# A change to a kernel

A Trainium2 kernel in raw Bass. Each change is traced through the code before it is run; then its result is given, and at the end why.

## The inputs

From the reference program:

~~~python
kernel_name = 'mk_adaln_d2_jaxref_r4_f5d11f'
~~~

The reference program's inputs, by name, type and shape:

~~~text
L0_attn_x: float32 [8, 512, 256]
L0_attn_norm_w: float32 [256]
L0_attn_Wq: float32 [256, 256]
L0_attn_Wk: float32 [256, 256]
L0_attn_Wv: float32 [256, 256]
L0_attn_Wqf: float32 [16, 16]
L0_attn_Wkf: float32 [16, 16]
L0_attn_Wout: float32 [512, 256]
L0_ffn_W_r: float32 [256, 256]
L0_ffn_W_k: float32 [256, 256]
L0_ffn_W_v: float32 [256, 256]
L0_ffn_mu_r: float32 [256]
L0_ffn_mu_k: float32 [256]
L0_c: float32 [8, 256]
L0_wmod: float32 [256, 1536]
L1_attn_w_qkv: float32 [256, 768]
L1_attn_w_proj: float32 [256, 256]
L1_attn_b_proj: float32 [256]
L1_ffn_w1_w: float32 [1024, 256]
L1_ffn_w1_s: float32 [1024]
L1_ffn_w2_w: float32 [1024, 256]
L1_ffn_w2_s: float32 [1024]
L1_ffn_h1_w: float32 [1024, 1024]
L1_ffn_h1_s: float32 [1024]
L1_ffn_h2_w: float32 [1024, 1024]
L1_ffn_h2_s: float32 [1024]
L1_ffn_w3_w: float32 [256, 1024]
L1_ffn_w3_s: float32 [256]
L1_c: float32 [8, 256]
L1_wmod: float32 [256, 1536]
~~~

## The kernel

This version passes the check below. Parts that the changes do not touch are left out, as marked.

~~~python
from contextlib import ExitStack
from dataclasses import dataclass
import numpy as np
import concourse.bass as bass
from concourse import mybir
F32 = mybir.dt.float32
F32R = mybir.dt.float32r
ALU = mybir.AluOpType
ACT = mybir.ActivationFunctionType
AX = mybir.AxisListType
P = 128
B = 8
S = 512
D = 256
NT = S // P
ND = D // P
NH = 16
HD = D // NH
# ... lines 19 to 22 left out
NHID = HID // P
NMOD = 6
# ... lines 25 to 32 left out
R = 32
class Fill:
    def __init__(self, slot, nth, full, free):
        self.slot, self.nth, self.full, self.free, self.before = slot, nth, full, free, []
def tally(order, *names):
    count = {}
    for step in order:
        if step[0] in names:
# ... lines 41 to 54 left out
ATT_WIDTH = (512, 512, 256)
# ... lines 56 to 59 left out
class Layer:
    sync: object
    gpsimd: object
    vector: object
    scalar: object
    tensor: object
    signals: dict
class Kept:
    def __init__(self, nc, ctx):
        def sb(name, shape, dt=F32):
            return ctx.enter_context(nc.sbuf_tensor("c_" + name, shape, dt))
# ... lines 71 to 78 left out
        self.modT = sb("modT", [P, (NMOD + 1) * ND, B])
        self.flag = sb("flag", [1, 2], mybir.dt.int32)
# ... lines 81 to 86 left out
        self.room = {slot: self.ps[:, banks[0]] if len(banks) == 1 else self.ps[:, banks[0]:banks[-1] + 1] for slot, banks in ROOMS.items()}
        self.filled = {slot: ctx.enter_context(nc.semaphore(f"{slot}_full")) for slot in ROOMS}
# ... lines 89 to 94 stand in the diff
PROBS = 4
XR = 3
# ... lines 97 to 105 stand in the diff
    if step[0] == "lin":
        return (2.6, 2.6, 1.7)[step[2]]
    if step[0] == "win":
        return (2.9, 1.5)[step[2]]
    return HOLD0.get(step[0], 0.0)
def needs_layer0(step):
# ... lines 112 to 114 left out
    if name == "stats":
        return [(("last", b - XR, 1), 9.0)]
# ... lines 117 to 123 stand in the diff
        return [(("norm", b), 6.0)]
    if name == "qk":
        return [(("hT", b, 1), 1.4), (("rms", b), 0.5), (("again", QUADS * b - 1), 0.5), (("tk", QUADS * b - 1), 0.5)]
# ... lines 127 to 140 left out
    if name == "lh":
        return [(("lv", n, 2), 1.5)]
    if name == "win":
        return [(("again", n), 1.4)]
    if name == "wv":
# ... lines 146 to 157 stand in the diff
    if name == "out":
        return [(("turn", b, i), 1.4) for i in range(4)] + [(("xg", b), 5.5)]
# ... lines 160 to 166 stand in the diff
        nth = 2 * b + step[2]
# ... lines 168 to 180 stand in the diff
def order_layer0():
    chains = [[] for _ in CHAINS0]
    def queue(i, *steps):
        for step in steps:
# ... lines 185 to 201 stand in the diff
    def slot_for(step):
        name = step[0]
        if name in ("wm", "lin", "win"):
# ... lines 205 to 210 left out
    def ready(step):
# ... lines 212 to 219 left out
        if slot and not (step[0] in ("lv", "wv") and step[2]):
            at = max(at, free[slot])
        if step[0] in ("lin", "win") and len(ring) >= PROBS:
# ... lines 223 to 241 left out
        if step[0] in ("lin", "win"):
# ... lines 243 to 246 left out
def first_layer(nc, ctx, room_ctx, kept, plan, fills, x_in_dram, norm_w, Wq, Wk, Wv, Wqf, Wkf, Wout, W_r, W_k, W_v, mu_r, mu_k, c, wmod, x_mid, next_weights, rope):
# ... lines 248 to 251 left out
    def sb(name, shape, dt=F32):
        return room_ctx.enter_context(nc.sbuf_tensor("a_" + name, shape, dt))
    def sem(name):
        return ctx.enter_context(nc.semaphore("a_" + name))
# ... lines 256 to 260 left out
    ident = identr[:].bitcast(F32)
    bandr = sb("bandr", [P, 512], F32R)
    wqk = sb("wqk", [P, ND, 2 * D])
    wv = sb("wv", [P, ND, D])
# ... lines 265 to 270 left out
    hg = sb("hg", [P, 2, D])
    h = sb("h", [P, NT, D])
    sq = sb("sq", [P, D])
    hT = sb("hT", [P, ND, S])
# ... lines 275 to 280 left out
    raw_next = [sb(f"raw_next{i}", [P, HID]) for i in range(2)]
    staged = [sb(f"staged{i}", [P, 512]) for i in range(2)]
# ... lines 283 to 288 stand in the diff
    wrT = sb("wrT", [P, ND, D])
    wkT = sb("wkT", [P, ND, D])
# ... lines 291 to 293 left out
    modT = sb("modT", [P, NMOD * ND, B])
    ga = sb("ga", [P, D])
    gb = sb("gb", [P, D])
    x = sb("x", [P, XR, NT, D])
    stats = sb("stats", [P, 2, NT, 6])
# ... lines 299 to 304 left out
    xT = sb("xT", [P, ND, S + 2])
# ... lines 306 to 328 left out
    s_setup = sem("dve_setup_step")
    s_ready = sem("weights_ready")
# ... lines 331 to 336 stand in the diff
    w_placed = [sem(f"staged{i}_placed") for i in range(2)]
    lows_zero = sem("low_bits_zeroed")
    low_ready = sem("low_bits_reduced")
    next_x = sem("next_x_loaded")
    x_in = [sem(f"x{i}_loaded") for i in range(XR)]
    dve_step = sem("dve_own_result")
# ... lines 343 to 349 stand in the diff
    sumsq_ready = sem("sumsq_ready")
# ... lines 351 to 358 left out
    pv_done = sem("value_products_done")
    x1_ready = sem("x_after_attention_ready")
# ... lines 361 to 364 left out
    rg_ready = sem("gated_r_ready")
    ka_ready = sem("squared_k_ready")
    x_done = sem("x_half_done")
    x_sent = sem("x_half_sent")
    x_v = x_in_dram.rearrange("b (t p) d -> b p t d", p=P)
    out_v = x_mid.rearrange("b (t p) d -> b p t d", p=P)
    rows = "(k p) n -> p k n"
# ... lines 372 to 375 left out
    def sync(sp):
        sp.dma_start(x[:, 0], x_v[0]).then_inc(x_in[0], 16)
        sp.dma_start(wm, wmod.rearrange(rows, p=P)).then_inc(s_wm, 16)
        for dst, src in ((wqk[:, :, 0:D], Wq.rearrange(rows, p=P)), (wqk[:, :, D:2 * D], Wk.rearrange(rows, p=P)),
                         (wv[:], Wv.rearrange(rows, p=P)), (raw[:, 0], W_r.rearrange(rows, p=P)), (raw[:, 1], W_k.rearrange(rows, p=P)),
                         (raw[:, 2], W_v.rearrange(rows, p=P)), (wout[:], Wout.rearrange(rows, p=P))):
            sp.dma_start(dst, src).then_inc(s_w, 16)
        sp.wait_ge(s_diag, 1)
        for i, w in enumerate((Wqf, Wkf)):
            for e in range(4):
                sp.dma_start(blocks[e * R:e * R + HD, i, e * R:e * R + HD], w).then_inc(s_blocks, 16)
        for b in range(1, XR):
            sp.dma_start(x[:, b], x_v[b]).then_inc(x_in[b], 16)
        for k in range(ND):
            sp.dma_start(cT_next[:, k, :], c_next[:, k * P:(k + 1) * P].rearrange("b p -> p b"), allow_slow_non_contiguous=True).then_inc(next_loaded, 16)
            sp.dma_start(wm_next[k], wmod_next[k * P:(k + 1) * P, :]).then_inc(next_loaded, 16)
        for dst, src in ((kept.s12[:, 0], w1_s), (kept.s12[:, 1], w2_s), (kept.s12[:, 2], h1_s), (kept.s12[:, 3], h2_s),
                         (kept.s3b[:, 0], w3_s), (kept.s3b[:, 1], b_proj)):
            sp.dma_start(dst, src.rearrange("(k p) -> p k", p=P), allow_slow_non_contiguous=True).then_inc(next_loaded, 16)
        def load(i):
            name, m, r = CHUNKS[i]
            w = weight[name]
            if r == 1:
                sp.dma_start(raw_next[i % 2][:], w[m * P:(m + 1) * P, :]).then_inc(raw_loaded[i % 2], 16)
# ... lines 400 to 405 stand in the diff
                         (kept.cossin[:, 0], rope[0].rearrange("(t p) d -> p t d", p=P)),
                         (kept.cossin[:, 1], rope[1].rearrange("(t p) d -> p t d", p=P))):
            sp.dma_start(dst, src).then_inc(rest_loaded, 16)
        def run(step):
            name, b = step[:2]
            if name == "wt":
# ... lines 412 to 414 left out
                sp.wait_ge(w_staged, nth + 1)
                if name == "w3":
                    to = kept.turned[name].rearrange("p (k n) -> p k n", n=D)[:, 4 * half:4 * half + 4, m * P:(m + 1) * P]
                else:
                    to = kept.turned[name][:, HID * m + 512 * half:HID * m + 512 * half + 512].rearrange("p (k n) -> p k n", n=P)
                sp.dma_start(to, staged[nth % 2][:].rearrange("p (k n) -> p k n", n=P)).then_inc(w_placed[nth % 2], 16)
# ... lines 421 to 426 stand in the diff
                sp.dma_start(out_v[b, :, 2 * half:2 * half + 2], x[:, b % XR, 2 * half:2 * half + 2]).then_inc(x_sent, 16)
                if half and b + XR < B:
                    sp.wait_ge(x_sent, 32 * (b + 1))
                    sp.dma_start(x[:, b % XR], x_v[b + XR]).then_inc(x_in[b % XR], 16)
                if half and b == 3:
                    for i in range(3):
                        sp.dma_start(kept.x[:, i], out_v[i]).then_inc(next_x, 16)
        return run
    def gpsimd(pool):
# ... lines 436 to 474 left out
        def run(step):
# ... lines 476 to 480 left out
            elif name == "qk" and b and step[2] == 0:
                u = fills["again", QUADS * b - 1]
                pool.wait_ge(filled[u.slot], u.full)
                nc.gpsimd.memset(nat[:, :, 0, :, HD:HD + 1], 0.0).then_inc(spare_zero, 1)
# ... lines 485 to 491 stand in the diff
                link(nc.gpsimd.tensor_tensor(h[:], h[:], ga[:].unsqueeze(1).broadcast_to([P, NT, D]), ALU.mult))
                nc.gpsimd.tensor_tensor(x[:, b % XR], x[:, b % XR], h[:], ALU.add).then_inc(xg_ready, 1)
            elif name == "lin":
# ... lines 495 to 518 left out
    def vector(dve):
# ... lines 520 to 555 left out
        def arrive(step):
            u = fills[step]
            dve.wait_ge(filled[u.slot], u.full)
            return room[u.slot], freed[u.slot]
# ... lines 560 to 568 left out
        def divide(step, lin):
            here, free = arrive(step)
            g = step[1] % QUADS
            turn = step[1] % 2
# ... lines 573 to 576 left out
            src = here.rearrange("p (t h v) -> p t h v", t=NT, v=R)
# ... lines 578 to 592 left out
        def run(step):
# ... lines 594 to 603 left out
            elif name == "flag":
# ... lines 605 to 608 left out
                nc.vector.tensor_scalar(kept.flag[:, 0:1], lowT[:, 0:1], 0.0, None, ALU.is_gt).then_inc(free, 1)
            elif name == "mod":
                here, free = arrive(step)
                dve.wait_ge(next_loaded, 16 * (2 * ND + 6))
                nc.vector.tensor_copy(kept.modT[:, 0:NMOD * ND].rearrange("p v b -> p (v b)"), here[:, 0:NMOD * ND * B]).then_inc(free, 1)
                u = fills[step]
                dve.wait_ge(freed[u.slot], u.free)
                modulation_setup(nc, dve, link, kept.modT, sgn, mag)
# ... lines 617 to 622 stand in the diff
                dve.wait_ge(x_in[b % XR], 16 * (b // XR + 1))
# ... lines 624 to 630 stand in the diff
                    ins = nc.vector.scalar_tensor_tensor(h[:, t], x[:, b % XR, t], meanvar[:, 0, t, 0:1], hg[:, 0], ALU.subtract, ALU.mult)
                link(ins)
                dve.wait_ge(rstd_ready[0], b + 1)
                for t in range(NT):
                    nc.vector.scalar_tensor_tensor(h[:, t], h[:, t], rstd[:, 0, t:t + 1], hg[:, 1], ALU.mult, ALU.add).then_inc(h_ready, 1)
# ... lines 636 to 638 left out
            elif name == "v":
# ... lines 640 to 642 left out
                if b >= 2 and i == 0:
                    z = QUADS * (b - 1) - 1
                    dve.wait_ge(pv_done, max(summed["lv", z, 2], summed["wv", z, 1]))
                dve.wait_ge(rstd_ready[1], b + 1)
                nc.vector.tensor_tensor(va[:, b % 2, tiles, :, 0:HD], here.rearrange("p (t h d) -> p t h d", t=2, d=HD),
                                        rstd[:, 1, tiles].unsqueeze(2).unsqueeze(3).broadcast_to([P, 2, NH, HD]), ALU.mult).then_inc(va_ready, 1)
                dve.wait_ge(va_ready, 2 * b + i + 1)
                dve.sem_inc(free, 1)
# ... lines 651 to 669 left out
            elif name == "out":
# ... lines 671 to 675 left out
                dve.wait_ge(x1_ready, 2 * b + i + 1)
                dve.sem_inc(free, 1)
# ... lines 678 to 684 left out
            elif name == "xT" and step[2]:
                dve.wait_ge(xT_ready, 2 * b + 2)
                for i in range(2):
# ... lines 688 to 690 left out
                    for k in range(ND):
                        nc.vector.scalar_tensor_tensor(mix[:, i, k], xT[:, k, 1:S + 1], mu[:, i, k:k + 1], mix[:, i, k], ALU.mult, ALU.add).then_inc(mix_ready, 1)
            elif name == "r":
                i = step[2]
# ... lines 695 to 701 stand in the diff
                link(nc.vector.tensor_scalar(ka[:, step[2]], here, 0.0, None, ALU.max))
                dve.sem_inc(free, 1)
                nc.vector.tensor_tensor(ka[:, step[2]], ka[:, step[2]], ka[:, step[2]], ALU.mult).then_inc(ka_ready, 1)
            elif name == "last":
                i = step[2]
                tiles = slice(2 * i, 2 * i + 2)
                dve.wait_ge(rg_ready, 2 * b + i + 1)
                free = gated(step, rg[:, tiles], x[:, b % XR, tiles], x_done)
                dve.wait_ge(x_done, 2 * b + i + 1)
                dve.sem_inc(free, 1)
        return run
    def scalar(act):
        for k in range(ND):
            act.dma_start(cT[:, k, :], c[:, k * P:(k + 1) * P].rearrange("b p -> p b"), allow_slow_non_contiguous=True).then_inc(s_c, 16)
        for dst, src in ((normw[:], norm_w), (mu[:, 0], mu_r), (mu[:, 1], mu_k)):
            act.dma_start(dst, src.rearrange("(k p) -> p k", p=P), allow_slow_non_contiguous=True).then_inc(s_small, 16)
# ... lines 718 to 720 left out
        def arrive(step):
            u = fills[step]
            act.wait_ge(filled[u.slot], u.full)
            return room[u.slot], freed[u.slot]
        def weights_room(step):
            nth = weighted[step]
            if nth > PROBS:
                old = ("lv" if step_of[nth - PROBS][0] == "lin" else "wv",) + step_of[nth - PROBS][1:]
                act.wait_ge(pv_done, summed[old])
            return probs[:, nth % PROBS]
        step_of = {nth: step for step, nth in weighted.items()}
        def run(step):
# ... lines 733 to 736 left out
            elif name == "wt":
                here, free = arrive(step)
                nth = 2 * b + step[2]
                if nth >= 2:
                    act.wait_ge(w_placed[nth % 2], 16 * (nth // 2))
                nc.scalar.copy(staged[nth % 2][:], here).then_inc(w_staged, 1)
                act.wait_ge(w_staged, nth + 1)
# ... lines 744 to 764 stand in the diff
                if b:
                    act.wait_ge(var_ready[1], b)
# ... lines 767 to 772 left out
                act.sem_inc(sumsq_ready, 1)
            elif name == "hT":
                here, free = arrive(step)
                k = step[2]
                nc.scalar.copy(hT[:, k], here).then_inc(hT_ready, 1)
                act.wait_ge(hT_ready, 2 * b + k + 1)
                act.sem_inc(free, 1)
# ... lines 780 to 817 left out
            elif name in ("lv", "wv") and step[2] == (2 if name == "lv" else 1):
                lin = name == "lv"
# ... lines 820 to 847 left out
    def tensor(pe):
# ... lines 849 to 871 left out
        def take(step):
            u = fills[step]
            for last in u.before:
                pe.wait_ge(freed[last.slot], last.free)
            return room[u.slot], filled[u.slot]
# ... lines 877 to 881 left out
        def gate_rows(step, which):
            here, full_sem = take(step)
            for i, v in enumerate(which):
                for k in range(ND):
                    ins = nc.tensor.transpose(here[:, i * D + k * P:i * D + (k + 1) * P],
                                              modT[:, v * ND + k, step[1]:step[1] + 1].broadcast_to([P, P]), ident)
            ins.then_inc(full_sem, 1)
# ... lines 889 to 908 left out
        def turn_quad(step):
# ... lines 910 to 918 left out
            for t in range(NT):
                src = natk(t) if name == "tk" else natq(t)
# ... lines 921 to 958 left out
        def values(step):
# ... lines 960 to 968 left out
            for at, (kb, o, *_) in enumerate(ATT_FILLS[j] if name == "lv" else WIN_FILLS[j]):
                if name == "lv":
                    q, pitch, first = S - kb * P, ATT_WIDTH[j], o
                elif j:
                    q, pitch, first = 192, 192, 0
                else:
                    q, pitch, first = ((192, 192, 0), (192, 192, 768), (P, P, 1536))[at]
# ... lines 976 to 980 left out
        def heads_back(step):
            here, full_sem = take(step)
            lin = step[0] == "lh"
# ... lines 984 to 1004 left out
        def feed(step):
# ... lines 1006 to 1017 left out
            src, w = (mix[:, 0], wrT) if name == "r" else (ka, wvT)
# ... lines 1019 to 1023 left out
        def turn_weights(step):
            here, full_sem = take(step)
# ... lines 1026 to 1033 left out
        def modulate_next(step):
            here, full_sem = take(step)
            pe.wait_ge(next_silu, 1)
            for j in range(NMOD * ND):
# ... lines 1038 to 1043 stand in the diff
            nc.tensor.transpose(here[0:1, 0:P], low[:, 0:1], ident).then_inc(full_sem, 1)
        def run(step):
            name = step[0]
            if name == "wt":
                turn_weights(step)
            elif name == "mod":
                modulate_next(step)
            elif name == "flag":
# ... lines 1052 to 1061 stand in the diff
                turn_norm(step, xn, xn_ready)
            elif name in ("qk", "v"):
# ... lines 1064 to 1078 left out
            elif name == "turn":
                turn_result(step)
            elif name == "out":
                project_out(step)
# ... lines 1083 to 1094 stand in the diff
        return [(("norm", b), 2.0)]
    if name == "proj":
        t = step[2]
        return [(("hT", b), 2.0)] + ([(("proj", b, t - 2), 2.6)] if t >= 2 else [])
# ... lines 1099 to 1120 left out
        half, i = step[2:]
        return [(("xT", b), 3.5)] if i == 0 and half == 0 else [(("up", b, half, i - 2), 3.0)]
    if name in ("h1", "h2"):
        half, i, j = step[2:]
# ... lines 1125 to 1132 left out
def weave(clock, done, chains):
    chains = [list(chain) for chain in chains if chain]
    out = []
    ahead = {x for chain in chains for x in chain}
    def ready(x):
        layer, step = x
# ... lines 1139 to 1155 left out
def maxima(b, g):
    return [("max", b, g, j) for j in range(len(MAX_FILLS))] + [("again", b, g)]
def order_layer1(tail):
# ... lines 1159 to 1161 left out
    def window(*chains, beside=()):
        nonlocal clock
        clock, steps = weave(clock, done, [there(chain) for chain in chains] + [list(beside)])
        o.extend(steps)
    def hidden(b, half):
        return [(name, b, half, i, j) for name in ("h1", "h2") for i in range(4) for j in range(2)]
# ... lines 1168 to 1172 left out
    window([("stats", 0), ("norm", 0)] + projected(0) + [x for g in range(QUADS) for x in maxima(0, g)],
           weighted(0, 0) + [("heads", 0, 1)] + weighted(0, 2), [("ga", 0), ("stats", 1)], beside=[(0, step) for step in tail])
    window([("norm", 1), ("heads", 0, 3), ("turn", 0, 0), ("turn", 0, 1), ("out", 0, 0), ("out", 0, 1), ("xT", 0)], projected(1) + maxima(1, 0) + maxima(1, 1))
# ... lines 1176 to 1182 stand in the diff
    o += [(1, ("last", B - 1, 1, t)) for t in range(2)]
    assert len(set(o)) == len(o)
# ... lines 1185 to 1202 left out
def both_orders():
    first, slots, _ = order_layer0()
    cut = max(i for i, step in enumerate(first) if step[0] in ("lv", "lh", "wv", "wh", "wt", "flag")) + 1
    return [(0, step) for step in first[:cut]] + order_layer1(first[cut:]), slots
def fills_of(plan, slots):
    fills, users = ({}, {}), [[] for _ in range(8)]
    nth, full, free = ({slot: 0 for slot in ROOMS} for _ in range(3))
    for layer, step in plan:
# ... lines 1211 to 1217 stand in the diff
        free[slot] += 2 if name == "proj" else 1
        fill = fills[layer][step] = Fill(slot, nth[slot], full[slot], free[slot])
# ... lines 1220 to 1225 left out
def second_layer(nc, ctx, room_ctx, kept, plan, both_fills, first, x_mid, out):
    fills = both_fills[1]
    def sb(name, shape, dt=F32):
        return room_ctx.enter_context(nc.sbuf_tensor("b_" + name, shape, dt))
    def sem(name):
        return ctx.enter_context(nc.semaphore("b_" + name))
# ... lines 1232 to 1234 left out
    s12, modT, flag, x = kept.s12, kept.modT, kept.flag, kept.x
    ident = identr[:].bitcast(F32)
    causal = causalr[:].bitcast(F32)
    gates = kept.va[:, 1].rearrange("p t h d -> p (t h d)")
    ga = gates[:, 0:2 * D].rearrange("p (v d) -> p v d", v=2)
    gb = gates[:, 2 * D:3 * D]
    stats = sb("stats", [P, 2, NT, 6])
# ... lines 1242 to 1262 left out
    hT = work[:, 1024:2048].rearrange("p (k s) -> p k s", k=ND)
# ... lines 1264 to 1270 left out
    hn_ready = sem("first_norm_tile_ready")
# ... lines 1272 to 1279 left out
    pv_done = sem("value_products_done")
    ga_ready = sem("attention_gates_ready")
    gb_ready = sem("feed_gate_ready")
    xg_ready = sem("x_plus_bias_ready")
    x1_ready = sem("x_after_attention_ready")
# ... lines 1285 to 1291 left out
    x_done = sem("x_half_done")
    x_sent = sem("x_half_sent")
# ... lines 1294 to 1296 left out
    def attention_over(engine):
        engine.wait_ge(first["pv_done"], (len(ATT_FILLS) + len(WIN_FILLS)) * QUADS * B)
# ... lines 1299 to 1305 left out
    def sync(sp):
        def load_weights(*which):
            for name in which:
                w = {"w1": w1T, "w2": w2T, "h1": h1T, "h2": h2T, "w3": w3T}[name]
                form = "p k n -> p (k n)" if name == "w3" else "p m k n -> p (m k n)"
                sp.dma_start(w[:].bitcast(F32).rearrange(form), kept.turned[name]).then_inc(weights_in[name], 16)
        for i in range(2):
# ... lines 1313 to 1329 stand in the diff
                if half and b == B - 1:
                    sp.wait_ge(x_sent, 32 * B)
        return run
    def gpsimd(pool):
# ... lines 1334 to 1338 left out
        def run(step):
# ... lines 1340 to 1343 left out
                    pool.wait_ge(filled[u.slot], u.full)
                    nc.gpsimd.memset(nat[:, :, 0, :, HD:HD + 1], 0.0).then_inc(spare_zero, 1)
# ... lines 1346 to 1352 stand in the diff
                g, j = step[2:]
                nth = (b * QUADS + g) * 3 + j
# ... lines 1355 to 1369 left out
    def vector(dve):
# ... lines 1371 to 1378 left out
        def arrive(step):
            u = fills[step]
            dve.wait_ge(filled[u.slot], u.full)
            return freed[u.slot]
# ... lines 1383 to 1393 left out
        def rotate(b, t):
# ... lines 1395 to 1397 left out
            src = room[slot_of(("proj", b, t))][:, 0].rearrange("p (h d) -> p h d", d=HD)
# ... lines 1399 to 1427 left out
        def split_input(b, half):
            if half == 0:
                dve.wait_ge(hfull_ready, b + 1)
            for k in range(ND):
                src = hfull[:, k, half * HALF:(half + 1) * HALF]
                link(nc.vector.tensor_copy(h2r[:, k, 0], src))
                nc.vector.tensor_tensor(h2r[:, k, 1], src, h2r[:, k, 0].bitcast(F32), ALU.subtract).then_inc(h2_ready, 1)
        def run(step):
# ... lines 1436 to 1449 left out
            elif name == "heads":
                free = arrive(step)
                src = room["misc"].rearrange("p (t h v) -> p t h v", t=NT, v=R)
# ... lines 1453 to 1470 left out
            elif name == "up":
# ... lines 1472 to 1481 left out
                dve.sem_inc(free, 1)
                nc.vector.tensor_copy(act_a[:, i, 0], z).then_inc(a_high, 1)
            elif name in ("h1", "h2") and step[4]:
                half, i = step[2:4]
                nth = ((b * 2 + half) * 2 + (name == "h2")) * 4 + i
                dst = (act_a if name == "h2" else act_b)[:, 2 * i:2 * i + 2]
                dve.wait_ge(gelu_ready, nth + 1)
                z = full[nth % 2].rearrange("p (m s) -> p m s", m=2)
                link(nc.vector.tensor_copy(dst[:, :, 0], z))
                nc.vector.tensor_tensor(dst[:, :, 1], z, dst[:, :, 0].bitcast(F32), ALU.subtract).then_inc(h_split, 1)
# ... lines 1492 to 1498 stand in the diff
        return run
    def scalar(act):
        attention_over(act)
        def arrive(step):
            u = fills[step]
            act.wait_ge(filled[u.slot], u.full)
            return room[u.slot], freed[u.slot]
        def run(step):
            name, b = step[:2]
            if name == "hT":
# ... lines 1509 to 1513 left out
                act.sem_inc(free, 1)
# ... lines 1515 to 1520 left out
            elif name in ("tq", "tk"):
                here, free = arrive(step)
                t = step[2]
                dst = qT if name == "tq" else kT
# ... lines 1525 to 1528 left out
            elif name == "att":
# ... lines 1530 to 1533 left out
                if nth >= 2:
                    act.wait_ge(pv_done, nth - 1)
# ... lines 1536 to 1541 left out
                act.sem_inc(free, 1)
            elif name == "values" and step[3] == 2:
                u = fills["values", b, step[2], 0]
                act.wait_ge(pv_done, 3 * (b * QUADS + step[2] + 1))
                if b + step[2]:
                    v = fills["heads", b, step[2] - 1] if step[2] else fills["heads", b - 1, QUADS - 1]
                    act.wait_ge(filled[v.slot], v.full)
                nc.scalar.copy(sums, room["acc"]).then_inc(freed[u.slot], 1)
# ... lines 1550 to 1569 stand in the diff
                    ins = nc.scalar.activation(hfull[:, k], here[:, k], ACT.Identity, bias=modT[:, 3 * ND + k, b:b + 1], scale=modT[:, 4 * ND + k, b:b + 1])
                ins.then_inc(hfull_ready, 1)
                act.wait_ge(hfull_ready, b + 1)
                act.sem_inc(free, 1)
# ... lines 1574 to 1580 left out
            elif name in ("h1", "h2") and step[4]:
# ... lines 1582 to 1584 left out
                if name == "h1" and i == 0:
                    act.wait_ge(pv_done, min(3 * QUADS * (b + 1) + 6 * (half + 1), 3 * QUADS * B))
# ... lines 1587 to 1595 left out
    def tensor(pe, before):
# ... lines 1597 to 1600 left out
        def take(step):
            u = fills[step]
            for last in u.before:
                pe.wait_ge(freed[last.slot], last.free)
            return room[u.slot], filled[u.slot]
# ... lines 1606 to 1608 left out
        def program(exact):
# ... lines 1610 to 1627 left out
            def turn_nat(step):
# ... lines 1629 to 1632 left out
                src = natq(t) if name == "tq" else natk(t)
# ... lines 1634 to 1667 left out
            def values(step):
# ... lines 1669 to 1689 left out
            def turn_result(step):
                b, i = step[1:]
                here, full_sem = take(step)
# ... lines 1693 to 1697 left out
            def project_out(step):
                b, i = step[1:]
                here, full_sem = take(step)
                u = fills["turn", b, 1]
                pe.wait_ge(freed[u.slot], u.free)
                for t in range(2):
                    for k in range(ND):
# ... lines 1705 to 1717 stand in the diff
                        pe.wait_ge(first[0], first[1] + k // first[2] + 1)
                    for i in range(2):
                        ins = nc.tensor.matmul(dst, view(w[:, m, k]), view(src[:, k, i]),
                                               start=(k == 0 and i == 0), stop=(k == nk - 1 and i == 1))
                return ins
            def gate_up(step):
                b, half, i = step[1:]
                here, full_sem = take(step)
                first = (h2_ready, (b * 2 + half) * ND, 1) if i == 0 else None
# ... lines 1727 to 1731 left out
            def hidden(step):
                name, b, half, i, j = step
                here, full_sem = take(step) if j == 0 else landing(step[:4] + (0,))
                if b + half + i + j == 0:
                    pe.wait_ge(weights_in[name], 16)
                if name == "h1":
                    first = (a_ready, (b * 2 + half) * NHID, 1) if i + j == 0 else None
                    ins = product(here[:, j * HALF:(j + 1) * HALF], h1T, 2 * i + j, act_a, NHID, first)
                else:
                    first = (h_split, (b * 2 + half) * 8, 2) if i + j == 0 else None
                    ins = product(here[:, j * HALF:(j + 1) * HALF], h2T, 2 * i + j, act_b, NHID, first)
                if j:
                    ins.then_inc(full_sem, 1)
# ... lines 1745 to 1757 left out
            for layer, step in rest:
# ... lines 1759 to 1777 left out
                elif name == "heads":
                    heads_back(step)
                elif name == "turn":
# ... lines 1781 to 1788 stand in the diff
                    hidden(step)
                elif name == "last":
# ... lines 1791 to 1799 left out
def layer1(nc, x_mid, w_qkv, w_proj, b_proj, w1_w, w1_s, w2_w, w2_s, h1_w, h1_s, h2_w, h2_s, w3_w, w3_s, c, wmod, rope, out):
# ... lines 1801 to 1803 left out
    turn = next(i for i, (layer, step) in enumerate(plan) if layer)
    with ExitStack() as ctx:
        kept = Kept(nc, ctx)
# ... lines 1807 to 1857 left out
~~~

## The check

Each version is built for the chip and then run in the instruction-level simulator with its race detector on. The run must end, and the outputs must be finite and agree with the reference within bounds. A version can fail by a data race, a semaphore race, a deadlock, NaN or inf, wrong values, a read of memory that it has not written, or a refusal by the build. The simulator fills memory that was never written with NaN and refuses most reads of bytes that still belong to an earlier tile. The race detector takes semaphore waits and drains, with what follows from them, as order. Queue order serves between TensorE's matmuls and transposes, except in the row-tile case below; on another engine it does not order a compute instruction's write after an earlier compute instruction's read, whatever the distance. It also counts as data races, when nothing orders them, two engines on one PSUM bank and 32-partition quadrant, reads included; two matmuls from different row tiles of one tiling mode into one bank and quadrant; and two Pool instructions in which different Q7 cores both read or both write the same 16 partitions, the cores being counted from each operand's start partition. A wait on an engine's compute instruction covers its earlier compute instructions. Most reads of SBUF or PSUM bytes last written under another tensor's name are refused, padding included.

## Change 1, to the kernel above

~~~diff
--- before.py
+++ after.py
@@ -89,6 +89,10 @@
         self.freed = {slot: ctx.enter_context(nc.semaphore(f"{slot}_free")) for slot in ROOMS}
         self.turned = {name: nc.dram_tensor("turned_" + name, (P, n), F32, kind="Internal").ap()
                        for name, n in (("w1", ND * HID), ("w2", ND * HID), ("h1", NHID * HID), ("h2", NHID * HID), ("w3", NHID * D))}
+        self.gate_rows = [nc.dram_tensor(f"gate_rows{i}", (n * ND * B, P), F32, kind="Internal").ap() for i, n in enumerate((NMOD, NMOD + 1))]
+    def gate_row(self, layer, v, b):
+        rows = self.gate_rows[layer].rearrange("(v k b) d -> v b k d", k=ND, b=B)[v, b]
+        return rows.unsqueeze(0).broadcast_to([P, ND, P])
 ROOMS = {"wide": (0, 1, 2, 3), "acc0": (4,), "acc1": (5,), "m0": (6,), "m1": (7,), "low": (0, 1), "high": (2, 3), "acc": (4,), "misc": (5,), "f0": (6,), "f1": (7,)}
 ROOM0 = {"wide": (0, 1, 2, 3), "acc0": (4,), "acc1": (5,), "m0": (6,), "m1": (7,)}
 RING = 4
@@ -97,9 +101,9 @@
 WIN_MAX = (((0, 0, 0, 128), (1, 128, 64, 192), (2, 320, 192, 192)), ((3, 0, 320, 192),))
 WIN_FILLS = (((0, 0, 192), (1, 192, 192), (3, 384, 128)), ((2, 0, 192),))
 COST0 = {"hg": 0.45, "ga": 0.25, "gb": 0.25, "hT": 0.45, "qk": 1.75, "v": 1.75, "tq": 0.45, "tk": 0.45, "fold": 0.9, "wm": 1.6, "again": 0.45,
-         "lin": 1.2, "lv": 1.1, "lh": 0.45, "win": 0.95, "wv": 0.9, "wh": 0.45, "turn": 0.45, "out": 3.5, "xT": 0.45, "wt": 0.45, "mod": 5.0, "flag": 0.2, "r": 1.75, "kk": 1.75, "last": 1.75}
+         "lin": 1.2, "lv": 1.1, "lh": 0.45, "win": 0.95, "wv": 0.9, "wh": 0.45, "turn": 0.45, "out": 3.5, "xT": 0.45, "wt": 0.45, "mod": 5.0, "rows": 0.2, "flag": 0.2, "r": 1.75, "kk": 1.75, "last": 1.75}
 HOLD0 = {"hg": 1.2, "ga": 0.9, "gb": 0.9, "hT": 1.2, "qk": 1.4, "v": 1.5, "tq": 1.3, "tk": 1.3, "fold": 1.4, "again": 1.3, "lh": 2.0, "wh": 1.7,
-         "turn": 1.3, "wt": 1.5, "mod": 1.0, "flag": 1.0, "out": 2.4, "xT": 1.4, "r": 1.3, "kk": 1.4, "last": 2.4}
+         "turn": 1.3, "wt": 1.5, "mod": 1.0, "rows": 1.0, "flag": 1.0, "out": 2.4, "xT": 1.4, "r": 1.3, "kk": 1.4, "last": 2.4}
 def hold_layer0(step):
     if step[0] == "wm":
         return (3.4, 1.7)[step[2]]
@@ -117,7 +121,7 @@
     if name == "hg":
         return [(("norm", b - 1), 0.0)]
     if name == "norm":
-        return [(("stats", b), 3.5), (("hg", b), 1.2), (("xg", b - 1), 5.5)]
+        return [(("stats", b), 3.5), (("xg", b - 1), 5.5)] + ([(("hg", 0), 1.2)] if b == 0 else [])
     if name == "hT":
         return [(("norm", b), 4.0)] + [(("v", b - 1, 1), 0.0)]
     if name == "rms":
@@ -146,12 +150,8 @@
         return [(("win", n, step[2]), (6.8, 3.4)[step[2]]), (("v", q, 1), 1.6)]
     if name == "wh":
         return [(("wv", n, 1), 1.5)]
-    if name == "ga":
-        return [(("out", b - 1, 1), 2.5)]
     if name == "xg":
-        return [(("ga", b), 1.0), (("hT", b, 1), 0.0), (("norm", b), 5.5)]
-    if name == "gb":
-        return [(("r", b - 1, 1), 3.5)]
+        return [(("out", b - 1, 1), 6.0), (("hT", b, 1), 0.0), (("norm", b), 5.5), (("rows", 0, 0), 6.0)]
     if name == "turn":
         i = step[2]
         return [((("lh", "wh")[i // 2], QUADS * b + 2 * (i % 2) + 1), 1.8), (("last", b - 1, 1), 2.0)]
@@ -160,7 +160,7 @@
     if name == "xT":
         return [(("out", b, 1), 6.8)]
     if name == "r":
-        return [(("xT", b, 1), 4.2), (("gb", b), 1.0)]
+        return [(("xT", b, 1), 4.2)]
     if name == "kk":
         return [(("xT", b, 1), 6.4)]
     if name == "wt":
@@ -168,13 +168,15 @@
         return ([(("wt", b - 2, 1), 7.0)] if b >= 2 else []) + ([(("wt", (nth - 2) // 2, nth % 2), 4.5)] if nth >= 2 else [])
     if name == "mod":
         return [(("v", 0, 1), 4.0)]
+    if name == "rows":
+        return [(("mod", 0), 12.0)] if step[2] else [(("hT", 0, 1), 0.0)]
     if name == "flag":
         return [(("wt", len(CHUNKS) - 1, 1), 3.5)]
     if name == "last":
         return [(("kk", b, 1), 1.5), (("r", b, 1), 2.5)]
     return []
 CHAINS0 = (("stats", "hg", "norm", "hT", "rms", "qk", "v"), ("tq", "tk", "fold", "wm", "again"), ("lin",), ("lv", "lh"), ("win",), ("wv", "wh"),
-           ("ga", "xg", "gb"), ("turn", "out", "xT", "r", "kk", "last"), ("mod", "wt", "flag"))
+           ("xg",), ("turn", "out", "xT", "r", "kk", "last"), ("mod", "rows", "wt", "flag"))
 AHEAD0 = {"stats": -8.8, "hg": -2.35, "norm": 4.0, "hT": 5.5, "rms": -14.65, "qk": -2.05, "v": -5.55, "tq": -7.25, "tk": -7.35, "fold": -0.15,
           "wm": 0.45, "again": -11.95, "lin": 1.2, "lv": 0.75, "lh": -0.55, "win": -15.7, "wv": 0.7, "wh": 1.75, "ga": -6.35, "xg": 9.85, "gb": 2.35,
           "turn": 5.2, "out": 2.9, "xT": 0.25, "r": 3.85, "kk": 12.55, "last": -8.7}
@@ -185,17 +187,19 @@
             first = QUADS * step[1] if step[0] in CHAINS0[0] + CHAINS0[6] + CHAINS0[7] else step[1]
             chains[i].append((first + AHEAD0[step[0]] + (0.2 * step[2] if len(step) > 2 else 0.0), step))
     for b in range(B):
-        queue(0, ("stats", b), ("hg", b), ("norm", b), ("hT", b, 0), ("hT", b, 1), ("rms", b), *(("qk", b, t) for t in range(NT)), ("v", b, 0), ("v", b, 1))
+        queue(0, ("stats", b), *([("hg", 0)] if b == 0 else []), ("norm", b), ("hT", b, 0), ("hT", b, 1), ("rms", b), *(("qk", b, t) for t in range(NT)), ("v", b, 0), ("v", b, 1))
         for n in range(QUADS * b, QUADS * b + QUADS):
             queue(1, ("tq", n), ("tk", n), ("fold", n), ("wm", n, 0), ("wm", n, 1), ("again", n))
             queue(2, ("lin", n, 0), ("lin", n, 1), ("lin", n, 2))
             queue(3, ("lv", n, 0), ("lv", n, 1), ("lv", n, 2), ("lh", n))
             queue(4, ("win", n, 0), ("win", n, 1))
             queue(5, ("wv", n, 0), ("wv", n, 1), ("wh", n))
-        queue(6, ("ga", b), ("xg", b), ("gb", b))
+        queue(6, ("xg", b))
         queue(7, *(("turn", b, i) for i in (0, 2, 1, 3)), ("out", b, 0), ("out", b, 1), ("xT", b, 0), ("xT", b, 1), ("r", b, 0), ("r", b, 1),
               ("kk", b, 0), ("kk", b, 1), ("last", b, 0), ("last", b, 1))
     chains[8] = [(2.0, ("mod", 0))] + [(2.2 + 0.6 * (2 * i + j), ("wt", i, j)) for i in range(len(CHUNKS)) for j in range(2)] + [(30.0, ("flag", 0))]
+    chains[8].insert(5, (chains[8][4][0], ("rows", 0, 1)))
+    chains[8].insert(0, (-20.0, ("rows", 0, 0)))
     clock, done, order, slots = 0.0, {}, [], {}
     free = {slot: 0.0 for slot in ROOM0}
     ring = []
@@ -283,6 +287,7 @@
     lows = sb("lows", [P, HID])
     low = sb("low", [P, 2])
     lowT = sb("lowT", [1, P])
+    gate_cols = sb("gate_cols", [(NMOD + 1) * ND * B, P])
     cT_next = sb("cT_next", [P, ND, B])
     cS_next = sb("cS_next", [P, ND, B])
     wout = sb("wout", [P, 2 * ND, D])
@@ -331,6 +336,9 @@
     next_loaded = sem("next_modulation_loaded")
     rest_loaded = sem("next_projections_loaded")
     next_silu = sem("next_silu_ready")
+    next_mod_ready = sem("next_modulation_ready")
+    rows_ready = sem("gate_rows_ready")
+    rows_placed = sem("gate_rows_placed")
     raw_loaded = [sem(f"raw_weights{i}_loaded") for i in range(2)]
     w_staged = sem("weights_staged")
     w_checked = sem("low_bits_collected")
@@ -343,7 +351,8 @@
     pool_step = sem("pool_own_result")
     var_ready = [sem(f"var{i}_ready") for i in range(3)]
     rstd_ready = [sem(f"rstd{i}_ready") for i in range(3)]
-    hg_ready = sem("norm_gates_ready")
+    hg_first = sem("first_norm_gates_ready")
+    hg_ready = sem("norm_gates_loaded")
     ga_ready = sem("attention_gate_ready")
     gb_ready = sem("feed_gate_ready")
     h_ready = sem("h_ready")
@@ -400,6 +409,8 @@
             else:
                 sp.dma_start(raw_next[i % 2][:].rearrange("p (m n) -> p m n", m=r),
                              w[m * r * P:(m + 1) * r * P, :].rearrange("(m p) n -> p m n", p=P)).then_inc(raw_loaded[i % 2], 16)
+        def load_gate(dst, v, b, ready):
+            sp.dma_start(dst.rearrange("p (k d) -> p k d", d=P), kept.gate_row(0, v, b)).then_inc(ready, 16)
         load(0)
         load(1)
         for dst, src in ((kept.wqkv[:], w_qkv.rearrange(rows, p=P)), (kept.wproj[:], w_proj.rearrange(rows, p=P)),
@@ -421,6 +432,25 @@
                 if half and i + 2 < len(CHUNKS):
                     sp.wait_ge(w_checked, i + 1)
                     load(i + 2)
+            elif name == "rows":
+                i = step[2]
+                sp.wait_ge(rows_ready, i + 1)
+                sp.dma_start(kept.gate_rows[i], gate_cols[0:(NMOD + i) * ND * B, :]).then_inc(rows_placed, 16)
+                if i == 0:
+                    sp.wait_ge(rows_placed, 16)
+                    load_gate(ga[:], 2, 0, ga_ready)
+                    load_gate(gb[:], 5, 0, gb_ready)
+            elif name == "rms" and b + 1 < B:
+                sp.wait_ge(rows_placed, 16)
+                sp.wait_ge(h_ready, NT * (b + 1))
+                load_gate(hg[:, 0], 1, b + 1, hg_ready)
+                load_gate(hg[:, 1], 0, b + 1, hg_ready)
+            elif name == "xT" and step[2] and b + 1 < B:
+                sp.wait_ge(x1_ready, 2 * (b + 1))
+                load_gate(ga[:], 2, b + 1, ga_ready)
+            elif name == "kk" and step[2] and b + 1 < B:
+                sp.wait_ge(rg_ready, 2 * (b + 1))
+                load_gate(gb[:], 5, b + 1, gb_ready)
             elif name == "last":
                 half = step[2]
                 sp.wait_ge(x_done, 2 * b + half + 1)
@@ -485,7 +515,7 @@
             elif name == "out" and step[2]:
                 power(2, b)
             elif name == "xg":
-                pool.wait_ge(ga_ready, b + 1)
+                pool.wait_ge(ga_ready, 16 * (b + 1))
                 pool.wait_ge(sumsq_ready, b + 1)
                 u = fills["hT", b, 1]
                 pool.wait_ge(filled[u.slot], u.full)
@@ -617,6 +647,7 @@
                 for k in range(ND):
                     link(nc.vector.tensor_scalar(kept.modT[:, NMOD * ND + k], kept.modT[:, 2 * ND + k], kept.s3b[:, 1, k:k + 1], None, ALU.mult))
                     link(nc.vector.tensor_scalar(kept.modT[:, 5 * ND + k], kept.modT[:, 5 * ND + k], kept.s3b[:, 0, k:k + 1], None, ALU.mult))
+                dve.sem_inc(next_mod_ready, 1)
                 link(nc.vector.tensor_scalar(kept.s12[:, 0], kept.s12[:, 0], 0.5, None, ALU.mult))
                 link(nc.vector.tensor_tensor(kept.s12[:, 1], kept.s12[:, 1], kept.s12[:, 0], ALU.mult))
             elif name == "stats":
@@ -624,7 +655,10 @@
                 statistics(0, x[:, b % XR], range(NT))
                 send_variance(0, 0)
             elif name == "norm":
-                dve.wait_ge(hg_ready, b + 1)
+                if b:
+                    dve.wait_ge(hg_ready, 32 * b)
+                else:
+                    dve.wait_ge(hg_first, 1)
                 if b:
                     dve.wait_ge(xg_ready, b)
                 for t in range(NT):
@@ -695,7 +729,7 @@
                 tiles = slice(2 * i, 2 * i + 2)
                 dve.wait_ge(tanh_ready, 2 * b + i + 1)
                 if i == 0:
-                    dve.wait_ge(gb_ready, b + 1)
+                    dve.wait_ge(gb_ready, 16 * (b + 1))
                 nc.vector.scalar_tensor_tensor(rg[:, tiles], rg[:, tiles], 1.0, gb[:].unsqueeze(1).broadcast_to([P, 2, D]), ALU.add, ALU.mult).then_inc(rg_ready, 1)
             elif name == "kk":
                 here, free = arrive(step)
@@ -744,21 +778,17 @@
                 act.sem_inc(free, 1)
             elif name == "hg":
                 here, free = arrive(step)
-                if b:
-                    act.wait_ge(h_ready, NT * b)
-                nc.scalar.copy(hg[:].rearrange("p v d -> p (v d)"), here).then_inc(hg_ready, 1)
-                act.wait_ge(hg_ready, b + 1)
+                nc.scalar.copy(hg[:].rearrange("p v d -> p (v d)"), here).then_inc(hg_first, 1)
+                act.wait_ge(hg_first, 1)
                 act.sem_inc(free, 1)
-            elif name in ("ga", "gb"):
-                here, free = arrive(step)
-                dst, ready = (ga, ga_ready) if name == "ga" else (gb, gb_ready)
-                if b:
-                    if name == "ga":
-                        act.wait_ge(x1_ready, 2 * b)
-                    else:
-                        act.wait_ge(rg_ready, 2 * b)
-                nc.scalar.copy(dst[:], here[:, 0:D]).then_inc(ready, 1)
-                act.wait_ge(ready, b + 1)
+            elif name == "rows":
+                here, free = arrive(step)
+                i = step[2]
+                n = (NMOD + i) * ND * B
+                if i:
+                    act.wait_ge(rows_placed, 16)
+                nc.scalar.copy(gate_cols[0:n], here[0:n, 0:P]).then_inc(rows_ready, 1)
+                act.wait_ge(rows_ready, i + 1)
                 act.sem_inc(free, 1)
             elif name == "norm":
                 act.wait_ge(h_ready, NT * (b + 1))
@@ -1038,6 +1068,13 @@
                 for k in range(ND):
                     ins = nc.tensor.matmul(here[:, j * B:(j + 1) * B], wm_next[k][:, j * P:(j + 1) * P], cS_next[:, k], start=(k == 0), stop=(k == ND - 1))
             ins.then_inc(full_sem, 1)
+        def turn_gates(step):
+            here, full_sem = take(step)
+            i = step[2]
+            if i:
+                pe.wait_ge(next_mod_ready, 1)
+            src = kept.modT if i else modT
+            nc.tensor.transpose(here[0:(NMOD + i) * ND * B, 0:P], src[:].rearrange("p v b -> p (v b)"), ident).then_inc(full_sem, 1)
         def turn_low(step):
             here, full_sem = take(step)
             pe.wait_ge(low_ready, 1)
@@ -1052,10 +1089,8 @@
                 turn_low(step)
             elif name == "hg":
                 gate_rows(step, (1, 0))
-            elif name == "ga":
-                gate_rows(step, (2,))
-            elif name == "gb":
-                gate_rows(step, (5,))
+            elif name == "rows":
+                turn_gates(step)
             elif name == "hT":
                 turn_norm(step, h, h_ready)
             elif name == "xT":
@@ -1083,12 +1118,12 @@
             elif name in ("r", "kk", "last"):
                 feed(step)
         return run
-    return Layer(sync, gpsimd, vector, scalar, tensor, {"pv_done": pv_done, "x_sent": x_sent, "x_done": x_done, "w_placed": w_placed,
+    return Layer(sync, gpsimd, vector, scalar, tensor, {"pv_done": pv_done, "x_sent": x_sent, "x_done": x_done, "w_placed": w_placed, "rows_placed": rows_placed,
                                                         "next_x": next_x, "rest_loaded": rest_loaded})
 HALF = S // 2
 MAX_FILLS = (((3, 0),), ((2, 0), (0, 384)), ((1, 0),))
 COST = {"hT": 0.9, "proj": 2.6, "tq": 0.45, "tk": 0.45, "max": 1.6, "again": 0.45, "att": 1.2, "values": 1.1, "heads": 0.45, "turn": 0.45,
-        "out": 1.75, "xT": 0.9, "ga": 0.45, "gb": 0.25, "split": 0.0, "stats": 0.0, "norm": 0.0, "up": 0.96, "h1": 1.9, "h2": 1.9, "last": 1.9}
+        "out": 1.75, "xT": 0.9, "ga": 0.0, "split": 0.0, "stats": 0.0, "norm": 0.0, "up": 0.96, "h1": 1.9, "h2": 1.9, "last": 1.9}
 def needs(step):
     name, b = step[:2]
     if name in ("hT", "ga"):
@@ -1176,7 +1211,7 @@
     for b in range(B):
         n, m = b + 1, b + 2
         window(weighted(n, 0), [("split", b, 0)] + [("last", b - 1, 1, t) for t in range(2)] + gated_units(b, 0))
-        window([("heads", n, 1)] + maxima(n, 2) + [("ga", n), ("gb", b)] + maxima(n, 3), hidden(b, 0))
+        window([("heads", n, 1)] + maxima(n, 2) + [("ga", n)] + maxima(n, 3), hidden(b, 0))
         window([("stats", m)] + weighted(n, 2), [("split", b, 1)] + [("last", b, 0, t) for t in range(2)] + gated_units(b, 1))
         window([("norm", m), ("heads", n, 3), ("turn", n, 0), ("turn", n, 1), ("out", n, 0), ("out", n, 1), ("xT", n)],
                projected(m) + maxima(m, 0) + maxima(m, 1), hidden(b, 1))
@@ -1211,7 +1246,7 @@
         name = step[0]
         if layer == 0 and (step not in slots or name in ("lv", "wv") and step[2]):
             continue
-        if layer == 1 and (name in ("split", "stats", "norm") or name in ("values", "last") and step[3] or name in ("h1", "h2") and step[4]):
+        if layer == 1 and (name in ("split", "stats", "norm", "ga") or name in ("values", "last") and step[3] or name in ("h1", "h2") and step[4]):
             continue
         slot = slot_of(step) if layer else slots[step]
         full[slot] += name not in ("values", "lv", "wv")
@@ -1313,17 +1348,31 @@
             sp.wait_ge(first["w_placed"][i], 16 * len(CHUNKS))
         attention_over(sp)
         load_weights("w1", "w2", "h1")
+        def load_attention_gates(b):
+            for i, v in enumerate((2, 6)):
+                sp.dma_start(ga[:, i].rearrange("p (k d) -> p k d", d=P), kept.gate_row(1, v, b)).then_inc(ga_ready, 16)
+        def load_feed_gate(b):
+            sp.dma_start(gb.rearrange("p (k d) -> p k d", d=P), kept.gate_row(1, 5, b)).then_inc(gb_ready, 16)
+        sp.wait_ge(first["rows_placed"], 32)
+        load_attention_gates(0)
+        load_feed_gate(0)
         def load_x(b):
             sp.dma_start(x[:, b % 3], x_v[b]).then_inc(x_in[b % 3], 16)
         def run(step):
             name, b = step[:2]
-            if name == "split" and b + step[2] == 0:
-                sp.wait_ge(first["x_sent"], 32 * B)
-                load_weights("h2", "w3")
+            if name == "split" and step[2] == 0:
+                if b == 0:
+                    sp.wait_ge(first["x_sent"], 32 * B)
+                    load_weights("h2", "w3")
+                if b + 1 < B:
+                    sp.wait_ge(x1_ready, 2 * (b + 1))
+                    load_attention_gates(b + 1)
             elif name == "last" and step[3]:
                 half = step[2]
                 sp.wait_ge(x_done, 2 * b + half + 1)
                 sp.dma_start(out_v[b, :, 2 * half:2 * half + 2], x[:, b % 3, 2 * half:2 * half + 2]).then_inc(x_sent, 16)
+                if half and b + 1 < B:
+                    load_feed_gate(b + 1)
                 if half and b + 3 < B:
                     sp.wait_ge(x_sent, 32 * (b + 1))
                     load_x(b + 3)
@@ -1346,7 +1395,7 @@
             elif name == "stats":
                 power(0, b)
             elif name == "ga":
-                pool.wait_ge(ga_ready, b + 1)
+                pool.wait_ge(ga_ready, 32 * (b + 1))
                 xb = x[:, b % 3]
                 nc.gpsimd.tensor_tensor(xb, xb, ga[:, 1:2, :].broadcast_to([P, NT, D]), ALU.add).then_inc(xg_ready, 1)
             elif name == "att":
@@ -1492,7 +1541,7 @@
             elif name == "last" and step[3]:
                 half = step[2]
                 if half == 0:
-                    dve.wait_ge(gb_ready, b + 1)
+                    dve.wait_ge(gb_ready, 16 * (b + 1))
                 free = gated(("last", b, half, 0), gb.unsqueeze(1), x[:, b % 3, 2 * half:2 * half + 2], x_done)
                 dve.wait_ge(x_done, 2 * b + half + 1)
                 dve.sem_inc(free, 1)
@@ -1550,20 +1599,6 @@
             elif name == "turn":
                 here, free = arrive(step)
                 nc.scalar.copy(oT[:, step[2]], here).then_inc(free, 1)
-            elif name == "ga":
-                here, free = arrive(step)
-                if b:
-                    act.wait_ge(x1_ready, 2 * b)
-                nc.scalar.copy(ga.rearrange("p v d -> p (v d)"), here).then_inc(ga_ready, 1)
-                act.wait_ge(ga_ready, b + 1)
-                act.sem_inc(free, 1)
-            elif name == "gb":
-                here, free = arrive(step)
-                if b:
-                    act.wait_ge(x_done, 2 * b)
-                nc.scalar.copy(gb, here[:, 0:D]).then_inc(gb_ready, 1)
-                act.wait_ge(gb_ready, b + 1)
-                act.sem_inc(free, 1)
             elif name == "xT":
                 here, free = arrive(step)
                 for k in range(ND):
@@ -1705,13 +1740,6 @@
                         ins = nc.tensor.matmul(here[:, t * D:(t + 1) * D], oT[:, k, (2 * i + t) * P:(2 * i + t + 1) * P], wproj[:, k],
                                                start=(k == 0), stop=(k == ND - 1))
                 ins.then_inc(full_sem, 1)
-            def gate_rows(step):
-                here, full_sem = take(step)
-                for i, v in enumerate((2, 6) if step[0] == "ga" else (5,)):
-                    for k in range(ND):
-                        ins = nc.tensor.transpose(here[:, i * D + k * P:i * D + (k + 1) * P],
-                                                  modT[:, v * ND + k, step[1]:step[1] + 1].broadcast_to([P, P]), ident)
-                ins.then_inc(full_sem, 1)
             def product(dst, w, m, src, nk, first):
                 for k in range(nk):
                     if first is not None and k % first[2] == 0:
@@ -1781,8 +1809,6 @@
                     turn_result(step)
                 elif name == "out":
                     project_out(step)
-                elif name in ("ga", "gb"):
-                    gate_rows(step)
                 elif name == "up":
                     gate_up(step)
                 elif name in ("h1", "h2"):
~~~

### Trace

**Step 1. The diff in order.**
- `Kept`: DRAM `gate_rows0` (96, 128) and `gate_rows1` (112, 128), plus a broadcast view `gate_row`.
- `COST0`, `HOLD0`, `needs_layer0`, `CHAINS0`, `queue`: `ga` and `gb` leave layer 0, `hg` stays for b=0 only, and `("rows",0,0)` and `("rows",0,1)` join chain 8.
- `gate_cols` [112, 128] in SBUF; new semaphores `next_mod_ready`, `rows_ready`, `rows_placed`, `hg_first`.
- Layer 0 `sync`: stores of `gate_cols`; loads of `hg`, `ga`, `gb` at `rms`, `xT`, `kk`.
- Layer 0 waits: `ga_ready` and `gb_ready` count 16 a block, `hg_ready` 32.
- Layer 0 `scalar`: the gate copies go, and a `rows` copy comes. `tensor`: `turn_gates`.
- Layer 1: `ga` loses its PSUM slot and `gb` its step. `sync` loads both gates, and Pool and DVE wait for 32 and 16 a block. The ScalarE copies and `gate_rows` are removed.

**Step 2. Do the shapes and indices agree?** `modT` is [128, 12, 8], so its flat view has 96 columns and the transpose lands in `here[0:96, 0:128]`. `kept.modT` is [128, 14, 8], which gives 112. Row (v·2+k)·8+b holds 128 values d. `"(v k b) d -> v b k d"` indexed `[v, b]` picks the same rows, and the destination split `(k d)` puts d at column k·128+d, as the removed transposes did. The operands are legal: PE writes PSUM, ScalarE copies it to SBUF, and the DMA touches only SBUF and DRAM. `gate_cols` is written on 0:n before 0:n is stored.

**Step 3. Is `gate_cols` reused safely?** For i=1 ScalarE first does `act.wait_ge(rows_placed, 16)`. The second store cannot be issued before `rows_ready` reaches 2, which that copy supplies, so only the first store's 16 can meet the wait. In `sync`, the loads of `ga` and `gb` stand behind `sp.wait_ge(rows_placed, 16)`. That closes the DRAM read after write, as the Trainium skill's DMA page asks (a completion wait, not queue order).

**Step 4. Is `kept.modT` complete for `rows` 1?** The last writes are linked tensor_scalars, then `dve.sem_inc(next_mod_ready, 1)`, a sequencer instruction. The PSUM page warns that such an increment does not mark completion by itself. Here each of the last writes goes through `link`, the helper the code uses before dependent DVE reads; its body is left out. `pe.wait_ge(next_mod_ready, 1)` then guards the transpose.

**Step 5. Layer 0 reloads.**
- `hg`: for b=0 SP waits `h_ready` 4 and loads block 1, so `hg_ready` reaches 32; `norm` 1 waits 32·1. A middle trip, b=3, waits 16 and brings 128, and `norm` 4 waits 128. At b=7 nothing loads. `h_ready` follows the second pass over `hg[:, 1]`, and `link(ins)` orders the first pass before it.
- `ga`: loaded at `xT` (b,1) after `x1_ready` 2(b+1), the threshold the removed copy used for its next block.
- `gb`: loaded after `rg_ready` 2(b+1), incremented by the instructions that read it.

Each next load follows the consumer of the last, so no count is met by a later transfer.

**Step 6. Can SP block itself in layer 0?** `rms` 0 waits for `rows_placed` 16, which only the SP step `rows` (0,0) can bring. `rms` needs `norm` plus 6.0. `rows` needs `hT` (0,1) plus 0.0, carries key -20.0 against -14.65, and heads its chain. The picker is left out, but these numbers put `rows` first. `xT` (b-1,1) at `out` plus 6.8 likewise comes before `norm` b+1, which needs `xg` b (`out` plus 6.0) and 5.5 more. No cycle shows.

**Step 7. Layer 1 buffers.** `ga` and `gb` lie in `kept.va[:, 1]`. SP loads them after `attention_over(sp)` and `first["rows_placed"]` 32. `load_attention_gates(b+1)` waits `x1_ready` 2(b+1), and `load_feed_gate(b+1)` follows `x_done` 2b+2. The counts are 32 and 16 a block, which match the waits.

**Step 8. What did the removed layer 1 blocks order besides the gates?** The Pool step is printed whole:
`pool.wait_ge(ga_ready, 32 * (b + 1))`, then `nc.gpsimd.tensor_tensor(xb, xb, ga[:, 1:2, :]...)`. It writes `x[:, b % 3]` in place. The question is what keeps that write behind the normalisation's read of the same x. `needs` gives `ga` the requirement `("norm", b)` plus 2.0, but that only shapes the order of the list and emits no wait.

Before the change, PE ran `gate_rows` for `ga` in its own queue. With `hT` b ahead of it (which waits for the normalised tiles), the chain was norm, PE `hT`, PE `ga`, `filled`, ScalarE copy, `ga_ready`, Pool. Now block 0's `ga_ready` comes from SP DMAs whose waits know nothing of `norm`.

**Step 9. Block 0 by hand.** SP: `attention_over`, weight loads, `rows_placed` 32, `load_attention_gates(0)`. So `ga_ready` reaches 32 with no wait on layer 1's `norm` 0. Pool: `stats` 0 runs `power(0, 0)`, whose input is the variance. That orders the statistics' reads, but `norm` uses the rstd Pool produces there, so its read of x[:, 0] comes after that Pool work. Next, `[("ga", 0), ("stats", 1)]` is its own chain in the first window, ready at `norm` plus 2.0.

Could another Pool wait sit between? The printed `filled` wait belongs to the memset in a nested branch, as in layer 0, where it is for b > 0. The `att` step needs hT, proj, turns and maxima, many units later, so `ga` 0 precedes it. Nothing orders DVE's read of x[:, 0] before Pool's write.

The body of layer 1's `norm` is left out. Its counterpart reads `x[:, b % XR, t]` in `scalar_tensor_tensor`, and `needs` ties `ga` to `norm`, which fits a read of x.

**Step 10. Later blocks.** For n≥1 `ga` n stands after `weighted(n, 0)`, so Pool's earlier `att` n steps probably wait on products that follow `norm` n; their lines are left out. Block 0 is the exposed place. If Pool really ran early, x plus bias would be normalised, but the detector reports the missing order either way.

**Step 11. Weighing.** Shapes, counts, DRAM round trip and layer 0 reloads hold. A deadlock on SP is possible only under an unlikely list order. The lost edge from `norm` 0 to Pool's in-place add on `x[:, 0]` follows from the printed waits and should be met as a data race in SBUF. The remaining doubt is the hidden body of `norm`.

Verdict before the run: it fails with a data race (chance of passing: 17 in 100).

### Result

The version failed with a data race.

~~~text
RaceCondition: Single-core race (core 0)
WRITE(c_x) without proper synchronization with prior op READ(c_x) which is DVE instruction #791, but this WRITE is only synchronized with DVE instructions through #790.
Prior Instruction I-3275 : DVE TensorScalarPtr wait:S[b_rstd0_ready]>=1 out=[dt.float32@b_work_set:[[4096, 128], [1, 256]]] in=[dt.float32@c_x_set:[[3072, 128], [1, 256]], dt.float32@b_meanvar_set:[[16, 128], [1, 1]], dt.float32@b_rstd_set:[[8, 128], [1, 1]]] op0=AluOpType.subtract reverse0=False op1=AluOpType.mult reverse1=False apply_transpose=False is_tensor_scalar_addr=False is_scalar_tensor_tensor=False is_tensor_tensor_scan=False negate_second_output=False  update:S[b_first_norm_tile_ready]++1
Current Instruction I-1117 :  PL TensorTensor wait:S[b_attention_gates_ready]>=32 out=[dt.float32@c_x_set:[[3072, 128], [1, 1024]]] in=[dt.float32@c_x_set:[[3072, 128], [1, 1024]], dt.float32@c_va_set+1344:[[2176, 128], [0, 4], [1, 256]]] op=AluOpType.add  update:S[b_x_plus_bias_ready]++1
~~~

## Trying a fix

Step 9 found this: DVE #791, which reads `c_x` under `b_rstd0_ready` >= 1, is `norm` 0, and Pool I-1117 adds behind only `b_attention_gates_ready` >= 32, reaching DVE #790. Pool must wait for `hn_ready`, which #791 itself increments, likely `NT` times a block.

~~~diff
--- before.py
+++ after.py
@@ -1397,4 +1397,5 @@
             elif name == "ga":
                 pool.wait_ge(ga_ready, 32 * (b + 1))
+                pool.wait_ge(hn_ready, NT * (b + 1))
                 xb = x[:, b % 3]
                 nc.gpsimd.tensor_tensor(xb, xb, ga[:, 1:2, :].broadcast_to([P, NT, D]), ALU.add).then_inc(xg_ready, 1)
~~~

The wait puts each in-place add after all four tile reads of its own block, middle blocks included. `norm` b stands before `ga` b in the plan, so no cycle shows. The count of four increments a block is the main risk, since the body of `norm` is left out: one too few leaves a race, one too many a deadlock. A race hidden behind the first one, in the new gate loads, is possible but less likely. Chance of passing: 85 in 100.

The patched version passed the check.

The run confirms that Pool's wait on `hn_ready` supplies the missing order; the patched version was not run on a chip. It cures the fault and keeps the change. The count of `NT` increments a block was inferred without the body of `norm`, which is left out, and the pass agrees with it. The wait in later blocks is not proven needed.

## Why change 1 failed

The rule comes from the check: a Pool write must be ordered behind an earlier DVE read of the same bytes by semaphore waits or drains, or by what follows from them. List order in `needs` emits no wait. Before the change, PE queue order likely protected the read, with `hT` and its wait for the normalised tiles ahead of the gate transposes; those lines are left out.

A chip is exposed too: the Trainium skill's architecture overview calls unsynchronised access by independent engines a real hazard. Pool could add the bias before DVE reads x (not run).

The trace in hindsight. Steps 8 and 9 decided it, and they hold: they name the pair, the block and the lost edge.

Step 4 rested on the left-out body of `link` and step 6 on the left-out picker. On this race, three main points rested on left-out lines: the old chain through PE `hT` (step 8), the read of x inside layer 1's `norm` (steps 8 and 9), and the protection of later blocks (step 10). The message settles the second. The first and third stay open, though the repair waits for every block.

The pass of the patched version shows no failure under this check from the other new paths: the DRAM round trip, the layer 0 reloads and SP's order in step 6. The trace named no second fault.

To carry over. When a producer moves from an engine's queue to DMAs, list what the old semaphore implied beyond its data. Here an in-place Pool add likely relied on it to stay behind a DVE read of the same x.
